# A change to a kernel

A Trainium2 kernel in raw Bass. Each change is traced through the code before it is run; then its result is given, and at the end why.

## The inputs

From the reference program:

~~~python
kernel_name = 'mk_perceiver_d2_seqx_r8_82b5a5'
~~~

The reference program's inputs, by name, type and shape:

~~~text
x: float32 [2, 128, 128]
ctx_1024: float32 [2, 2048, 128]
fside_BxSxS2_0: float32 [2, 128, 2048]
mask_1xSxS2_if1: int32 [1, 128, 2048]
mask_BxSxS2_ik1: int32 [2, 128, 2048]
L0_xattn_Wq: float32 [128, 128]
L0_xattn_bq: float32 [128]
L0_xattn_Wk: float32 [128, 128]
L0_xattn_bk: float32 [128]
L0_xattn_Wv: float32 [128, 128]
L0_xattn_bv: float32 [128]
L0_xattn_Wo: float32 [128, 128]
L0_xattn_bo: float32 [128]
L0_attn_W_write: float32 [128, 128]
L0_attn_W_read: float32 [128, 128]
L0_attn_decay: float32 []
L0_attn_log_alpha: float32 []
L0_ffn_w_gate: float32 [8, 128]
L0_ffn_w_fc: float32 [8, 64, 128]
L0_ffn_w_proj: float32 [8, 128, 64]
L1_xattn_wq_k: float32 [128, 128]
L1_xattn_wq_b: float32 [128]
L1_xattn_wk_k: float32 [128, 128]
L1_xattn_wk_b: float32 [128]
L1_xattn_wv_k: float32 [128, 128]
L1_xattn_wv_b: float32 [128]
L1_xattn_wo_k: float32 [128, 128]
L1_xattn_wo_b: float32 [128]
L1_attn_W_qkv: float32 [384, 128]
L1_attn_b_qkv: float32 [384]
L1_ffn_norm_g: float32 [128]
L1_ffn_norm_b: float32 [128]
L1_ffn_slot_g: float32 [128]
L1_ffn_slot_b: float32 [128]
L1_ffn_scale: float32 [1]
L1_ffn_slot_embeds: float32 [16, 64, 128]
L1_ffn_Wg: float32 [16, 128, 256]
L1_ffn_bg: float32 [16, 256]
L1_ffn_Wu: float32 [16, 128, 256]
L1_ffn_bu: float32 [16, 256]
L1_ffn_Wd: float32 [16, 256, 128]
L1_ffn_bd: float32 [16, 128]
~~~

## The kernel

This version passes the check below. Parts that the changes do not touch are left out, as marked.

~~~python
from contextlib import ExitStack
import concourse.bass as bass
from concourse import mybir
ALU = mybir.AluOpType
ACT = mybir.ActivationFunctionType
AX_X = mybir.AxisListType.X
F32 = mybir.dt.float32
BF16 = mybir.dt.bfloat16
I32 = mybir.dt.int32
B, N, D, T = 2, 128, 128, 2048
C = T // 128
HALF = T // 2
HEADS, DH = 16, 8
PARTS = 3
ROWS = PARTS * PARTS * DH
E0, I0 = 8, 64
E1, SLOTS, F1 = 16, 64, 256
NS = E1 * SLOTS
PAIRS = E1 // 2
EPS = 1e-5
MASKED = 1e9
CAUSAL = 1e30
FAR = 3e38
# ... lines 24 to 29 stand in the diff
S1_SCALE = float(DH) ** -0.5
# ... lines 31 to 37 stand in the diff
         ("wq1_b", 1), ("bq_self", 1), ("bk_self", 1), ("norm_g", 1), ("norm_b", 1), ("slot_g", 1), ("slot_b", 1), ("scale", 1))
SIGNALS = """
start_in first_in second_in third_in ctxt_in0 ctxt_in1 ctxr_in mask0_in mask1_in0 mask1_in1 g_in0 g_in1 slots_in wg_in wu_in wd_in bd_in
ones_set dve_chain pool_chain mask0_ready spread_ready
var_ready rstd_ready xn_ready xnt_psum xnt_ready
# ... lines 43 to 52 stand in the diff
ln_psum ln_max combine_exp ls_psum ls_max dispatch_exp dispatch_ready dt_psum dt_dve dt_act ct_psum ct_dve ct_act
sl_psum slots_ready g_psum u_psum gate_ready hmid_ready eo_psum eo_ready y_psum out_ready out_saved
""".split()
def columns(packed, names):
    views, at = {}, 0
# ... lines 58 to 61 left out
def build(nc, a, out, k_dram, q_dram):
    with ExitStack() as ctx:
        def sb(name, shape, dt=F32):
            return ctx.enter_context(nc.sbuf_tensor(name, shape, dt))
        s = {name: ctx.enter_context(nc.semaphore(name)) for name in SIGNALS}
        keys_in = [s[f"keys_in{i}"] for i in range(RING)]
        start = sb("start", [128, sum(n for _, n in START)])
        first = sb("first", [128, sum(n for _, n in FIRST)])
# ... lines 70 to 72 left out
        ident = w["ident"]
# ... lines 74 to 77 left out
        g_t = sb("g_t", [128, B, C, N])
# ... lines 79 to 83 left out
        lg = sb("lg", [128, 2, T])
        pg = sb("pg", [128, 2, T])
        pc = sb("pc", [128, 2, 512])
# ... lines 87 to 89 left out
        k_full = [pc[:, :, :].rearrange("p a n -> p (a n)"), se_t[:, :]]
        se = se_t[:, :].rearrange("p (k d) -> p k d", d=D)
        spread = sb("spread", [128, 4, 5 * PARTS * DH], BF16)
# ... lines 93 to 95 left out
        wd = g_t[:, :, :, :].rearrange("p b c n -> p (b c n)").rearrange("p (e k o) -> p e k o", e=E1, k=2)
        bd = kw[:, 2 * T:2 * T + PAIRS * D].rearrange("p (k o) -> p k o", k=PAIRS)
        weights = [t.rearrange("p (c h n) -> p c h n", c=C, h=2)
                   for t in (pg[:, :, :].rearrange("p a t -> p (a t)"), kw[:, 0:2 * T])]
        x = [w["x"].rearrange("p (b d) -> p b d", b=B)] + [sb(f"x{i}", [128, B, D])[:, :, :] for i in range(1, 6)]
        xb = sb("xb", [128, B, D])
        xn = sb("xn", [128, B, D])
        xnt = sb("xnt", [128, B, N + 2])
        stats = sb("stats", [128, 8, 6])
        mv = sb("mv", [128, 8, 2])
        ve = sb("ve", [128, 8])
# ... lines 107 to 112 stand in the diff
        q_split = sb("q_split", [128, PARTS, B * N], BF16)
        heads_sb = sb("heads_sb", [128, 256])
        cols = sb("cols", [128, 96])
        m0 = cols[:, 0:4]
        flag, nflag, bias0, m0c, den0, rinv0 = (cols[:, 4 + 2 * i:6 + 2 * i] for i in range(6))
# ... lines 118 to 126 left out
        den1 = sb("den1", [128, ITEMS])
        rinv1 = sb("rinv1", [128, ITEMS])
        router = sb("router", [128, 8, B * E0])
        versus = sb("versus", [128, 3, B * E0 * E0])
        ps = ctx.enter_context(nc.psum_tensor("ps", [128, 8, 512], F32))
        def wide(slot):
            return ps[:, 2 * slot:2 * slot + 2, :].rearrange("p a n -> p (a n)")
        combine = lg[:, 0, :].rearrange("p (b k n) -> p b k n", b=B, k=PAIRS)
        combine_t = lg[:, 1, :].rearrange("p (b k n) -> p b k n", b=B, k=PAIRS)
# ... lines 136 to 141 left out
        hid = lg[:, 0, 0:1024]
        hid_t = lg[:, 1, 0:1024].rearrange("p (b k n) -> p b k n", b=B, k=4)
# ... lines 144 to 147 left out
        def xt(b):
            return xnt[:, b, 1:N + 1]
# ... lines 150 to 152 left out
        def _(sp):
            sp.dma_start(start[:, :], a["start"]).then_inc(s["start_in"], 16)
            sp.dma_start(first[:, :], a["first"]).then_inc(s["first_in"], 16)
            sp.dma_start(ctx_t[:, 0, :], a["ctx_t"][:, 0, :]).then_inc(s["ctxt_in0"], 16)
            sp.dma_start(mask0.bitcast(I32), a["mask0"]).then_inc(s["mask0_in"], 16)
            sp.dma_start(ctx_t[:, 1, :], a["ctx_t"][:, 1, :]).then_inc(s["ctxt_in1"], 16)
            sp.dma_start(second[:, 0:sum(n for _, n in SECOND)], a["second"]).then_inc(s["second_in"], 16)
            sp.dma_start(ctx_r[:, :, :, :], a["ctx_r"]).then_inc(s["ctxr_in"], 16)
            sp.dma_start(third[:, :], a["third"]).then_inc(s["third_in"], 16)
            def load_mask(b):
                sp.dma_start(mask1[:, b, :].bitcast(I32), a["mask1"][:, b, :]).then_inc(s[f"mask1_in{b}"], 16)
            def load_group(b):
                sp.dma_start(g_t[:, b], a["g_t"][:, b]).then_inc(s[f"g_in{b}"], 16)
            def save_keys(b):
                sp.wait_ge(s["k_parts"], 2 * b + 2)
                for p in range(PARTS):
                    sp.dma_start(k_dram[b, :, p], k_parts[:, p, b, :]).then_inc(s[f"k_saved{b}"], 16)
            def load_keys(i):
                b, h = i // HEADS, i % HEADS
                if i >= RING:
                    sp.wait_ge(s["scores_psum"], 2 * (i - RING) + 2)
                sp.dma_start(keys[:, i % RING, :], k_dram[b, h].rearrange("p d t -> (p d) t").unsqueeze(0)
                             .to_broadcast([PARTS, PARTS * DH, T])).then_inc(keys_in[i % RING], 16)
# ... lines 176 to 178 left out
            sp.wait_ge(s["s0_masked"], 4)
            load_group(1)
            save_keys(0)
            sp.wait_ge(s["k_saved0"], 16 * PARTS)
# ... lines 183 to 185 left out
            def save_queries(b):
                for r in range(PARTS):
                    sp.dma_start(q_dram[r, b].rearrange("d h n -> h d n"), q_split[:, r, b * N:(b + 1) * N])                      .then_inc(s[f"q_saved{b}"], 16)
            def load_queries(b, heads, signal):
                sp.wait_ge(s[f"q_saved{b}"], 16 * PARTS)
                for r in range(PARTS):
                    sp.dma_start(queries[PARTS * DH * r:PARTS * DH * (r + 1), b, heads, :].rearrange("r h n -> r (h n)"),
                                 q_dram[r, b][:, heads].rearrange("d h n -> d (h n)").unsqueeze(0)
                                 .to_broadcast([PARTS, DH, (heads.stop - heads.start) * N])).then_inc(signal, 16)
            sp.wait_ge(s["q_parts"], PARTS)
# ... lines 196 to 198 left out
            sp.wait_ge(s["k_saved1"], 16 * PARTS)
            sp.wait_ge(s["vp_psum"], 4)
            sp.wait_ge(s["o0_psum"], 2)
# ... lines 202 to 206 left out
            for i in range(RING, ITEMS):
                load_keys(i)
                if i == RING:
                    load_queries(1, slice(0, HEADS), s["queries_in1"])
                if i % 3 == 0 and i // 3 - 2 < len(extra):
                    to, frm, signal = extra[i // 3 - 2]
                    if signal == "wd_in":
                        sp.wait_ge(s["pg_dve"], 2 * HEADS)
# ... lines 215 to 221 stand in the diff
            sp.wait_ge(s["out_saved"], 16)
        @block.gpsimd
        def _(pool):
            chain = [0]
            def link(ins):
                chain[0] += 1
                ins.then_inc(s["pool_chain"], 1)
                pool.wait_ge(s["pool_chain"], chain[0])
# ... lines 230 to 232 left out
            link(pool.memset(minus_half[:, :], -0.5))
            pool.memset(ones[:, :], 1.0).then_inc(s["ones_set"], 1)
            pool.memset(xnt[:, :, 0:1], 0.0).then_inc(s["ones_set"], 1)
            link(pool.memset(spread[:, :, :], 0.0))
            inverse_root(0)
            pool.wait_ge(s["mask0_in"], 16)
            pool.tensor_scalar(mask0, mask0.bitcast(I32), -MASKED, MASKED, ALU.mult, ALU.add).then_inc(s["mask0_ready"], 1)
            def split(kb):
# ... lines 241 to 243 left out
                pool.wait_ge(s["kp_copied"], kb + 1)
# ... lines 245 to 251 left out
            def bias_values(vb):
                b, half = vb // 2, vb % 2
                pool.wait_ge(s["v_copied"], vb + 1)
                rows = v[:, b, half * 8:half * 8 + 8, :]
                pool.tensor_tensor(rows, rows, w["wv1_b_rows"].unsqueeze(1).to_broadcast([128, 8, D]), ALU.add)\
                    .then_inc(s["v_ready"], 1)
            pool.wait_ge(s["third_in"], 16)
            pool.tensor_scalar(spread[:, :, 2 * PARTS * DH:3 * PARTS * DH].rearrange("q n (p d) -> q n p d", p=PARTS),
                               w["select"].rearrange("q (n d) -> q n d", n=4).unsqueeze(2)
                               .to_broadcast([128, 4, PARTS, DH]), 1.0, 0.0, ALU.mult, ALU.add).then_inc(s["spread_ready"], 1)
# ... lines 262 to 267 left out
            widen_mask(0)
            inverse_root(3)
            bias_values(0)
            bias_values(1)
# ... lines 272 to 278 stand in the diff
                for n, q in enumerate((1, 3)):
                    pool.wait_ge(s["pt_copied"], 2 * i + n + 1)
                    if n == 0 and i == 2:
                        pool.wait_ge(s["k_saved1"], 16 * PARTS)
                    if n == 0 and i % 2 == 0 and i >= 4:
                        pool.wait_ge(s["pv_psum"], i // 2 - 1)
                    pool.tensor_tensor(weights[i // 2 % 2][:, 4 * q:4 * q + 4, i % 2, :],
                                       pc[:, n, :].rearrange("p (c n) -> p c n", c=4), g_t[:, b, 4 * q:4 * q + 4, :], ALU.mult)\
                        .then_inc(s["pg_pool"], 1)
# ... lines 288 to 292 left out
        def _(act):
            act.wait_ge(s["first_in"], 16)
            act.activation(e1col, w["decay"], ACT.Exp, scale=-1.0).then_inc(s["decay_exp"], 1)
            act.wait_ge(s["decay_one"], 1)
            act.activation(lgam, e1col, ACT.Ln).then_inc(s["decay_log"], 1)
            act.activation(alpha, w["log_alpha"], ACT.Exp).then_inc(s["decay_exp"], 1)
            for b in range(B):
                act.wait_ge(s["s0_args"], b + 1)
                act.activation(lg[:, b, :], lg[:, b, :], ACT.Exp, bias=bias0[:, b:b + 1], scale=nflag[:, b:b + 1],
                               accum_out=den0[:, b:b + 1]).then_inc(s["s0_exp"], 1)
            act.wait_ge(s["second_in"], 16)
            act.wait_ge(s["decay_one"], 2)
            act.activation(w["steps"], w["steps"], ACT.Exp, scale=lgam).then_inc(s["decay_log"], 1)
            def copy_keys(kb):
                b, half = kb // 2, kb % 2
                act.wait_ge(s["kp_psum"], kb + 1)
                if kb >= 2:
                    act.wait_ge(s["k_parts"], kb - 1)
                act.activation(k_full[kb % 2], wide(kb % 2), ACT.Identity, bias=w["wk1_b"])
                act.activation(k_parts[:, 0, b, half * HALF:(half + 1) * HALF], wide(kb % 2), ACT.Identity,
                               bias=w["wk1_b"]).then_inc(s["kp_copied"], 1)
            def copy_values(vb):
                b, half = vb // 2, vb % 2
# ... lines 316 to 329 stand in the diff
                act.wait_ge(s["qr_psum"], g + 1)
                act.activation(queries[:, 0, 4 * g:4 * g + 4, :].rearrange("r h n -> r (h n)"), ps[0:ROWS, 4 + g, :],
                               ACT.Copy).then_inc(s["queries_ready"], 1)
            copy_queries(0)
            copy_queries(1)
            def exponentials(i):
                act.wait_ge(s["scores_masked"], 2 * i + 2)
                act.activation(ring[i % 3], ring[i % 3], ACT.Exp, bias=mn[:, 2 * (i % 3) + 1:2 * (i % 3) + 2],
                               scale=-1.0, accum_out=den1[:, i:i + 1]).then_inc(s["exp_ready"], 1)
            def copy_quarter(i, n):
# ... lines 340 to 346 stand in the diff
                    act.wait_ge(s["heads_psum"], g)
                act.activation(heads_sb[:, :], ps[:, 6, 0:256], ACT.Copy).then_inc(s["heads_copied"], 1)
            exponentials(0)
            for i in range(ITEMS):
                if i % 2 == 0 and i >= 4:
# ... lines 352 to 359 stand in the diff
            act.wait_ge(s["gain_ready"], 2)
            act.activation(se_t[:, :], wide(0), ACT.Identity, scale=sg, bias=sbias).then_inc(s["set_ready"], 1)
            act.wait_ge(s["k2_psum"], 1)
            act.activation(t1[:, :], ps[:, 5, 0:256], ACT.Identity, bias=w["bk_self"]).then_inc(s["k2_ready"], 1)
            for b in range(B):
                act.wait_ge(s["cs_masked"], b + 1)
                act.activation(lg[:, 0, b * N:(b + 1) * N], lg[:, 0, b * N:(b + 1) * N], ACT.Exp, bias=m2[:, b:b + 1],
# ... lines 367 to 373 left out
            for g in (2, 3):
                act.wait_ge(s["dt_psum"], g + 1)
                act.activation(dispatch_group(g), bank_group(g), ACT.Copy).then_inc(s["dt_act"], 1)
            for b in range(B):
                act.wait_ge(s["ln_max"], b + 1)
                act.activation(combine[:, b, :, :], wide(b).rearrange("p (k n) -> p k n", k=PAIRS), ACT.Exp,
                               bias=m_c[:, b:b + 1], accum_out=den_c[:, b:b + 1]).then_inc(s["combine_exp"], 1)
# ... lines 381 to 390 left out
            act.wait_ge(s["ct_psum"], 2)
            act.activation(combine_t[:, 1], wide(1).rearrange("p (k n) -> p k n", k=PAIRS), ACT.Copy).then_inc(s["ct_act"], 1)
# ... lines 393 to 395 left out
        def _(dve):
            chain = [0]
            def link(ins):
                chain[0] += 1
                ins.then_inc(s["dve_chain"], 1)
                dve.wait_ge(s["dve_chain"], chain[0])
            def step(ins):
                chain[0] += 1
                ins.then_inc(s["dve_chain"], 1)
            def normalise(xin, xout, k, between=None):
                for b in range(B):
                    step(dve.bn_stats(stats[:, b, :], xin[:, b, :]))
                dve.wait_ge(s["dve_chain"], chain[0])
                for b in range(B):
                    step(dve.bn_aggr(mv[:, b, :], stats[:, b, :]))
                dve.wait_ge(s["dve_chain"], chain[0])
# ... lines 412 to 416 left out
                for b in range(B):
                    dve.tensor_scalar(xout[:, b, :], xin[:, b, :], mv[:, b, 0:1], rstd[:, b:b + 1],
                                      ALU.subtract, ALU.mult).then_inc(s["xn_ready"], 1)
# ... lines 420 to 423 left out
            def fold_sources():
                dve.wait_ge(s["first_in"], 16)
                dve.tensor_tensor(t2[:, 0:1], w["bq"], w["bk"], ALU.mult).then_inc(s["fold_src"], 1)
                dve.tensor_scalar(wob[:, :], w["wo"], w["bv"], None, ALU.mult).then_inc(s["fold_src"], 1)
# ... lines 428 to 432 left out
            dve.wait_ge(s["decay_exp"], 1)
            dve.tensor_scalar(e1col, e1col, 1.0, None, ALU.add).then_inc(s["decay_one"], 1)
# ... lines 435 to 441 left out
            for b in range(B):
# ... lines 443 to 454 left out
                dve.scalar_tensor_tensor(out=bias0[:, o], in0=m0c[:, o], scalar=rowc[:, o], in1=f,
                                         op0=ALU.subtract, op1=ALU.mult).then_inc(s["s0_args"], 1)
            dve.wait_ge(s["decay_log"], 1)
            dve.tensor_scalar(lgam, lgam, -1.0, None, ALU.mult).then_inc(s["decay_one"], 1)
            link(dve.tensor_tensor(xb[:, :, :], x[0], w["bo_rows"].unsqueeze(1).to_broadcast([128, B, D]), ALU.add))
            link(dve.tensor_tensor(xb[:, :, :], xb[:, :, :],
                                   folds[:, 256:384].unsqueeze(1).to_broadcast([128, B, D]), ALU.add))
            for b in range(B):
# ... lines 463 to 466 left out
                link(dve.reciprocal(rinv0[:, b:b + 1], den0[:, b:b + 1]))
            def end_cross_attention(b):
                dve.wait_ge(s["y0_psum"], b + 1)
                link(dve.scalar_tensor_tensor(out=x[1][:, b, :], in0=ps[:, 7, b * N:(b + 1) * N],
                                              scalar=rinv0[:, b:b + 1], in1=xb[:, b, :], op0=ALU.mult, op1=ALU.add))
            for b in range(B):
                dve.wait_ge(s["o0_psum"], b + 1)
                dve.tensor_copy(t1[:, b * N:(b + 1) * N], ps[:, 6, b * N:(b + 1) * N]).then_inc(s["o0_ready"], 1)
                end_cross_attention(b)
            def zero_future():
                dve.wait_ge(s["decay_log"], 2)
# ... lines 478 to 490 stand in the diff
            link(dve.tensor_tensor(x[2][:, :, :], x[1][:, :, :], xb[:, :, :], ALU.add))
            normalise(x[2], xn, 2)
            keep_transpose(2)
            l, shifted, ex, rank, wts, gates = (router[:, i, :] for i in (0, 1, 2, 3, 4, 5))
# ... lines 495 to 497 left out
            def over_rest(t):
                return t.unsqueeze(2).to_broadcast([128, B, E0])
            dve.wait_ge(s["rl_psum"], 1)
            link(dve.tensor_copy(l, ps[:, 7, 0:16]))
            link(dve.tensor_reduce(top, by_batch(l), AX_X, ALU.max))
            dve.tensor_tensor(by_batch(shifted), by_batch(l), over_rest(top), ALU.subtract).then_inc(s["logits_max"], 1)
            me = by_batch(l).unsqueeze(3).to_broadcast([128, B, E0, E0])
            cube = [versus[:, i, :].rearrange("p (b e j) -> p b e j", b=B, e=E0) for i in range(3)]
            for b in range(B):
                other = by_batch(l)[:, b, :].unsqueeze(1).to_broadcast([128, E0, E0])
                link(dve.tensor_tensor(cube[0][:, b], other, me[:, b], ALU.is_gt))
                link(dve.tensor_tensor(cube[1][:, b], other, me[:, b], ALU.is_equal))
                link(dve.tensor_tensor(cube[1][:, b], cube[1][:, b], w["lower"].rearrange("p (e j) -> p e j", e=E0), ALU.mult))
            link(dve.tensor_tensor(versus[:, 2, :], versus[:, 0, :], versus[:, 1, :], ALU.add))
            link(dve.tensor_reduce(rank, versus[:, 2, :].rearrange("p (e j) -> p e j", j=E0), AX_X, ALU.add))
            dve.wait_ge(s["router_exp"], 1)
            link(dve.scalar_tensor_tensor(out=wts, in0=rank, scalar=1.5, in1=ex, op0=ALU.is_lt, op1=ALU.mult))
            link(dve.tensor_reduce(pair, by_batch(wts), AX_X, ALU.add))
# ... lines 516 to 529 stand in the diff
                dve.tensor_tensor(sbias, w["slot_b"], w["scale"], ALU.mult).then_inc(s["gain_ready"], 1)
            normalise(x[3], xn, 3, next_bias)
            keep_transpose(3)
            link(dve.tensor_tensor(xb[:, :, :], x[3][:, :, :], w["wo1_b_rows"].unsqueeze(1).to_broadcast([128, B, D]), ALU.add))
            dve.wait_ge(s["q1_psum"], 1)
            link(dve.tensor_scalar(t0[:, :], ps[:, 5, 0:256], w["wq1_b"], -S1_SCALE, ALU.add, ALU.mult))
            for p in range(PARTS - 1):
                dve.tensor_copy(q_split[:, p, :], t0[:, :]).then_inc(s["q_parts"], 1)
                dve.wait_ge(s["q_parts"], p + 1)
                if p == 0:
                    link(dve.tensor_tensor(t0[:, :], t0[:, :], q_split[:, p, :], ALU.subtract))
            dve.tensor_tensor(q_split[:, 2, :], t0[:, :], q_split[:, 1, :], ALU.subtract).then_inc(s["q_parts"], 1)
            def mask_scores(i, half):
                b, slot = i // HEADS, 2 * (i % 3) + half
                if i % HEADS == 0:
                    dve.wait_ge(s["mask1_ready"], b + 1)
                dve.wait_ge(s["scores_psum"], 2 * i + half + 1)
                if half == 0 and i >= 3:
                    dve.wait_ge(s["pt_psum"], 4 * (i - 2))
                if half:
                    dve.wait_ge(s["scores_masked"], 2 * i + 1)
                dve.tensor_tensor_reduce(ring[i % 3][:, half * HALF:(half + 1) * HALF], wide(half),
# ... lines 552 to 569 stand in the diff
                        dve.wait_ge(s["slots_in"], 16)
                    link(dve.bn_stats(stats[:, k, :], se[:, k, :]))
                    link(dve.bn_aggr(mv[:, k, :], stats[:, k, :]))
                    if k == 7:
                        dve.tensor_scalar(ve[:, :], mv[:, :, 1:2].rearrange("p b o -> p (b o)"), EPS, None, ALU.add)\
                           .then_inc(s["var_ready"], 1)
                elif k >= 10:
                    dve.wait_ge(s["rstd_ready"], 5)
                    for t in range(2 * (k - 10), 2 * (k - 10) + 2):
                        dve.tensor_scalar(se[:, t, :], se[:, t, :], mv[:, t, 0:1], rstd[:, t:t + 1],
                                          ALU.subtract, ALU.mult).then_inc(s["se_ready"], 1)
            mask_scores(0, 0)
            mask_scores(0, 1)
# ... lines 583 to 595 stand in the diff
            link(dve.reciprocal(rinv1[:, :], den1[:, :]))
            dve.wait_ge(s["heads_psum"], ITEMS // 2)
            dve.tensor_tensor(t0[:, :].rearrange("p (i d) -> p i d", d=DH), ps[:, 6, 256:512].rearrange("p (i d) -> p i d", d=DH),
                              rinv1[:, :].unsqueeze(2).to_broadcast([128, ITEMS, DH]), ALU.mult).then_inc(s["at_ready"], 1)
            dve.wait_ge(s["att_psum"], 1)
            dve.tensor_copy(t1[:, :], ps[:, 4, 0:256]).then_inc(s["att_ready"], 1)
            dve.wait_ge(s["wo_psum"], 1)
            link(dve.tensor_tensor(x[4][:, :, :].rearrange("p b d -> p (b d)"), ps[:, 5, 0:256],
                                   xb[:, :, :].rearrange("p b d -> p (b d)"), ALU.add))
# ... lines 605 to 607 left out
            dve.tensor_scalar(t0[:, :], ps[:, 7, 0:256], w["bq_self"], -S0_SCALE, ALU.add, ALU.mult).then_inc(s["q2_ready"], 1)
            dve.wait_ge(s["cs_psum"], 1)
            for b in range(B):
                dve.tensor_tensor_reduce(lg[:, 0, b * N:(b + 1) * N], ps[:, 4, b * N:(b + 1) * N], w["future"], 1.0, FAR,
                                         ALU.add, ALU.min, m2[:, b:b + 1]).then_inc(s["cs_masked"], 1)
            dve.wait_ge(s["v2_psum"], 1)
            dve.tensor_tensor(t2[:, :].rearrange("p (b n) -> p b n", b=B), ps[:, 3, 0:256].rearrange("p (b n) -> p b n", b=B),
                              w["bv_rows"].unsqueeze(1).to_broadcast([128, B, D]), ALU.add).then_inc(s["v2_ready"], 1)
            dve.wait_ge(s["pst_psum"], 1)
            dve.tensor_copy(t1[:, :], ps[:, 5, 0:256]).then_inc(s["pst_ready"], 1)
# ... lines 618 to 624 left out
            dve.tensor_scalar(t0[:, :], ps[:, 6, 0:256], w["norm_g"], w["norm_b"], ALU.mult, ALU.add).then_inc(s["xft_ready"], 1)
# ... lines 626 to 642 left out
            def combine_maximum(b):
                dve.wait_ge(s["ln_psum"], b + 1)
                dve.tensor_reduce(m_c[:, b:b + 1], wide(b), AX_X, ALU.max, negate=True).then_inc(s["ln_max"], 1)
# ... lines 646 to 653 left out
            for n in range(2):
                dve.wait_ge(s["sl_psum"], n + 1)
                dve.tensor_copy(slots_t[:, n * PAIRS:(n + 1) * PAIRS, :, :].rearrange("p e b n -> p b e n"),
                                wide(2 + n).rearrange("p (b e n) -> p b e n", b=B, e=PAIRS)).then_inc(s["slots_ready"], 1)
            dve.wait_ge(s["combine_exp"], 2)
            link(dve.reciprocal(rinv_c, den_c))
            dve.wait_ge(s["bd_in"], 16)
            def by_gate(e):
# ... lines 662 to 664 left out
                for k in range(2):
                    dve.wait_ge(s["gate_ready"], 2 * e + k + 1)
                    dve.scalar_tensor_tensor(out=hmid[:, e % 4, k, :], in0=ps[:, 6 + e % 2, k * 128:(k + 1) * 128],
                                             scalar=w["bu"][:, 2 * e + k:2 * e + k + 1], in1=gate_h[:, e % 2, k, :],
                                             op0=ALU.add, op1=ALU.mult).then_inc(s["hmid_ready"], 1)
            def add_down_bias(p):
                dve.wait_ge(s["eo_psum"], p + 1)
                if p >= 2:
# ... lines 673 to 682 stand in the diff
                by_gate(2 * p + 1)
            add_down_bias(PAIRS - 1)
            dve.wait_ge(s["y_psum"], PAIRS)
            for b in range(B):
                dve.scalar_tensor_tensor(out=x[4][:, b, :], in0=ps[:, b, 0:128], scalar=rinv_c[:, b:b + 1],
                                         in1=x[5][:, b, :], op0=ALU.mult, op1=ALU.add).then_inc(s["out_ready"], 1)
        @block.tensor
        def _(pe):
            mm, tp = pe.matmul, pe.transpose
            def transpose_rows(k, ready, src=xn):
                for b in range(B):
                    pe.wait_ge(s["xn_ready"], ready + b + 1)
                    ins = tp(ps[:, 6, b * N:(b + 1) * N], src[:, b, :], ident)
                ins.then_inc(s["xnt_psum"], 1)
            def keep_busy(n, bank):
                for _ in range(n):
                    mm(ps[:, bank, 0:128], ones[:, :], ones[:, :], start=True, stop=True)
# ... lines 700 to 708 left out
            mm(ps[:, 7, 386:387], ones[:, :], t2[:, 0:1], start=True, stop=True).then_inc(s["fold_psum"], 1)
# ... lines 710 to 714 left out
            mm(ps[:, 4, 0:256], folds[:, 0:128], xt2, start=True, stop=True).then_inc(s["qp_psum"], 1)
# ... lines 716 to 729 left out
            def project_keys(kb):
                b, half = kb // 2, kb % 2
                if kb < 2:
                    pe.wait_ge(s["s0_masked"], 3 + kb)
                else:
                    pe.wait_ge(s["kp_copied"], kb - 1)
# ... lines 736 to 739 left out
            def project_values(vb):
                b, half = vb // 2, vb % 2
                if vb < 2:
                    pe.wait_ge(s["kp_copied"], 3 + vb)
                else:
                    pe.wait_ge(s["v_copied"], vb - 1)
# ... lines 746 to 769 left out
            def project_context(b):
                pe.wait_ge(s["o0_ready"], b + 1)
                mm(ps[:, 7, b * N:(b + 1) * N], t1[:, b * N:(b + 1) * N], folds[:, 128:256], start=True, stop=True)\
# ... lines 773 to 779 left out
                weigh_context(0, q)
                transpose_first(1, q)
            project_context(0)
            for q in range(4):
# ... lines 784 to 794 stand in the diff
            ins.then_inc(s["st_psum"], 1)
# ... lines 796 to 806 stand in the diff
            pe.wait_ge(s["xnt_ready"], 3)
            for b in range(B):
                ins = mm(ps[:, 7, b * E0:(b + 1) * E0], xt(b), w["wgate_t"], start=True, stop=True)
            ins.then_inc(s["rl_psum"], 1)
            for b in range(B):
                ins = mm(ps[:, 4 + b, :], xt(b), w["wfc_t"], start=True, stop=True)
# ... lines 813 to 830 stand in the diff
            pe.wait_ge(s["third_in"], 16)
            mm(ps[:, 5, 0:256], w["wq1"], xt2, start=True, stop=True).then_inc(s["q1_psum"], 1)
            project_values(3)
            def spread_queries(g):
                rows = slice(32 * g, 32 * g + 32)
                for j in range(4):
                    for r in range(PARTS):
# ... lines 838 to 840 left out
                        ins = mm(ps[0:ROWS, 4 + g, j * N:(j + 1) * N], spread[rows, j, at:at + ROWS],
                                 q_split[rows, r, 0:N], start=(r == 0), stop=(r == PARTS - 1))
                ins.then_inc(s["qr_psum"], 1)
            def scores(i, half):
                b, h = i // HEADS, i % HEADS
                if half == 0:
# ... lines 847 to 851 left out
                    if i == HEADS // 2:
                        pe.wait_ge(s["queries_in0"], 16 * PARTS)
                    if i == HEADS:
                        pe.wait_ge(s["queries_in1"], 16 * PARTS)
                if i >= 1:
                    pe.wait_ge(s["scores_masked"], 2 * i + half - 1)
                for n in range(2):
                    at = half * HALF + n * 512
                    ins = mm(ps[:, 2 * half + n, :], queries[:, b, h, :], keys[:, i % RING, at:at + 512],
# ... lines 861 to 871 stand in the diff
                    c = 4 * q + n
                    ins = tp(ps[:, bank, n * 128:(n + 1) * 128], ring[i % 3][:, c * 128:(c + 1) * 128], ident)
                ins.then_inc(s["pt_psum"], 1)
            def weigh_values(g, q):
                i = 2 * g
                b, h = i // HEADS, i % HEADS
                if q == 0 and h == 0:
# ... lines 879 to 885 stand in the diff
                             weights[g % 2][:, c, :, :].rearrange("p h n -> p (h n)"), start=(q == 0), stop=(q == 3))
                if q == 3:
                    ins.then_inc(s["pv_psum"], 1)
            def gather_heads(g):
                pe.wait_ge(s["heads_copied"], g + 1)
                for n in range(2):
                    i = 2 * g + n
                    ins = mm(ps[:, 6, 256 + i * DH:256 + (i + 1) * DH], heads_sb[:, n * 128:(n + 1) * 128],
                             w["select"][:, (i % 4) * DH:(i % 4 + 1) * DH], start=True, stop=True)
                ins.then_inc(s["heads_psum"], 1)
# ... lines 896 to 946 left out
            mm(ps[:, 7, 0:256], w["wqkv_t"][:, 0:128], xt2, start=True, stop=True).then_inc(s["q2_psum"], 1)
            mm(ps[:, 5, 0:256], w["wqkv_t"][:, 128:256], xt2, start=True, stop=True).then_inc(s["k2_psum"], 1)
# ... lines 949 to 979 left out
            def transpose_dispatch(g):
                pe.wait_ge(s["dispatch_ready"], g + 1)
                for t in range(4):
                    ins = tp(ps[:, 4 + g, t * 128:(t + 1) * 128], dispatch_t[:, 4 * g + t, :], ident)
                ins.then_inc(s["dt_psum"], 1)
# ... lines 985 to 1005 left out
            def down(p):
# ... lines 1007 to 1009 left out
                for b in range(B):
                    for k in range(2):
                        for j in range(2):
                            e = 2 * p + j
                            ins = mm(ps[64 * j:64 * j + 64, 2 + p % 2, b * N:(b + 1) * N],
                                     hmid[:, e % 4, k, b * SLOTS:(b + 1) * SLOTS], wd[:, e, k, :], start=(k == 0), stop=(k == 1))
                ins.then_inc(s["eo_psum"], 1)
            def back(p):
                pe.wait_ge(s["eo_ready"], p + 1)
                for b in range(B):
                    ins = mm(ps[:, b, 0:128], combine_t[:, b, p, :], eo[:, p % 2, b, :], start=(p == 0), stop=(p == PAIRS - 1))
                ins.then_inc(s["y_psum"], 1)
            combine_logits(0)
            transpose_dispatch(0)
# ... lines 1024 to 1033 stand in the diff
                pe.wait_ge(s[name], 32)
# ... lines 1035 to 1048 stand in the diff
            down(0)
            up(3)
            for p in range(1, PAIRS):
                if p + 1 < PAIRS:
# ... lines 1053 to 1055 left out
                if p + 1 < PAIRS:
                    up(2 * p + 3)
            back(PAIRS - 1)
def kernel(**inputs):
# ... lines 1060 to 1069 left out
    e, o = np.arange(E0)[:, None], np.arange(E0)[None, :]
# ... lines 1071 to 1076 left out
    parts = {
        "ident": np.eye(128, dtype=f), "x": i["x"].transpose(1, 0, 2).reshape(N, B * D),
        "wq_t": i["L0_xattn_Wq"].T, "wk_t": i["L0_xattn_Wk"].T, "wv_t": i["L0_xattn_Wv"].T, "wo": i["L0_xattn_Wo"],
        "bo_rows": rows(i["L0_xattn_bo"]), "bq": col(i["L0_xattn_bq"]), "bk": col(i["L0_xattn_bk"]),
        "bv": col(i["L0_xattn_bv"]), "decay": rows(i["L0_attn_decay"]), "log_alpha": rows(i["L0_attn_log_alpha"]),
# ... lines 1082 to 1088 stand in the diff
        "wq1": i["L1_xattn_wq_k"], "wo1": i["L1_xattn_wo_k"], "wo1_b_rows": rows(i["L1_xattn_wo_b"]),
        "wqkv_t": i["L1_attn_W_qkv"].T, "bv_rows": rows(qkv_b[256:384]),
        "future": np.where(p > j, f(CAUSAL), f(0)).astype(f), "select": select.reshape(128, 4 * DH),
        "norm_g_rows": rows(i["L1_ffn_norm_g"]), "norm_b_rows": rows(i["L1_ffn_norm_b"]),
        "bg": i["L1_ffn_bg"].reshape(2 * E1, 128).T, "bu": i["L1_ffn_bu"].reshape(2 * E1, 128).T,
# ... lines 1094 to 1098 left out
    arrays = {
        "start": np.concatenate([parts[n] for n, _ in START], axis=1),
        "first": np.concatenate([parts[n] for n, _ in FIRST], axis=1),
        "second": np.concatenate([parts[n] for n, _ in SECOND], axis=1),
        "third": np.concatenate([parts[n] for n, _ in THIRD], axis=1),
        "ctx_t": c.transpose(2, 0, 1), "ctx_r": c.reshape(B, C, 128, D).transpose(2, 0, 1, 3),
        "g_t": i["fside_BxSxS2_0"].reshape(B, N, C, 128).transpose(3, 0, 2, 1),
# ... lines 1106 to 1123 left out
~~~

## The check

Each version is built for the chip and then run in the instruction-level simulator with its race detector on. The run must end, and the outputs must be finite and agree with the reference within bounds. A version can fail by a data race, a semaphore race, a deadlock, NaN or inf, wrong values, a read of memory that it has not written, or a refusal by the build. The simulator fills memory that was never written with NaN and refuses most reads of bytes that still belong to an earlier tile. The race detector takes semaphore waits and drains, with what follows from them, as order. Queue order serves between TensorE's matmuls and transposes, except in the row-tile case below; on another engine it does not order a compute instruction's write after an earlier compute instruction's read, whatever the distance. It also counts as data races, when nothing orders them, two engines on one PSUM bank and 32-partition quadrant, reads included; two matmuls from different row tiles of one tiling mode into one bank and quadrant; and two Pool instructions in which different Q7 cores both read or both write the same 16 partitions, the cores being counted from each operand's start partition. A wait on an engine's compute instruction covers its earlier compute instructions. Most reads of SBUF or PSUM bytes last written under another tensor's name are refused, padding included.

## Change 1, to the kernel above

~~~diff
--- before.py
+++ after.py
@@ -24,6 +24,8 @@
 ITEMS = B * HEADS
 WARM_UP = 10
 F0, F1, F2, F3, F4, F5 = 2,2,2,8,2,10
+QUARTER_BANKS = (4, 5, 4, 7)
+LATE = ITEMS - 2
 SE_ITEM = 18
 RING = 4
 S0_SCALE = float(D) ** -0.5
@@ -31,7 +33,7 @@
 START = (("ident", 128), ("x", B * D))
 FIRST = (("wq_t", 128), ("wk_t", 128), ("wv_t", 128), ("wo", 128), ("bo_rows", 128),
          ("bq", 1), ("bk", 1), ("bv", 1), ("decay", 1), ("log_alpha", 1), ("wk1_b", 1))
-SECOND = (("wk1", 128), ("wv1", 128), ("steps", 128), ("causal", 128), ("ww_t", 128), ("wr_t", 128),
+SECOND = (("wk1", 128), ("wv1", 128), ("steps", 128), ("causal", 128), ("ww", 128), ("wr_t", 128),
           ("wgate_t", E0), ("lower", E0 * E0), ("wfc_t", E0 * I0), ("wproj_t", E0 * I0))
 THIRD = (("wv1_b_rows", 128), ("wq1", 128), ("wo1", 128), ("wo1_b_rows", 128), ("wqkv_t", 384), ("bv_rows", 128), ("future", 128),
          ("select", 4 * DH), ("norm_g_rows", 128), ("norm_b_rows", 128), ("bg", 2 * E1), ("bu", 2 * E1),
@@ -43,10 +45,10 @@
 fold_src fold_psum fold_ready qp_psum qp_ready row_psum xb_ready
 mask1_ready s0_psum s0_masked s0_args s0_exp pt0_psum pt0_ready o0_psum o0_ready y0_psum x_ready
 kp_psum kp_copied k_parts k_saved0 k_saved1 keys_in0 keys_in1 keys_in2 keys_in3 vp_psum v_copied v_ready
-decay_exp decay_one decay_log v0_psum v0_ready st_psum sm_ready rd_psum rd_ready ro_psum
-h0_psum rl_psum logits_max router_exp gates_ready gelu0_ready hw_ready ht_psum ht_ready f0_psum
+decay_exp decay_one decay_log rw_psum rw_ready v0_psum v0_ready st_psum sm_ready ro_psum
+h0_psum rl_psum logits_max router_exp gates_ready gelu0_ready hw_ready ht_psum ht_dve ht_act f0_psum
 q1_psum q_parts qr_psum queries_ready q_saved0 q_saved1 queries_in0 queries_in1
-scores_psum scores_masked exp_ready pt_psum pt_copied pg_dve pg_pool pv_psum heads_copied heads_psum
+scores_psum scores_masked exp_ready pt_psum pt_copied pg_dve pg_pool pg_late pv_psum heads_copied heads_psum
 at_ready att_psum att_ready wo_psum
 q2_psum k2_psum v2_psum q2_ready k2_ready v2_ready gain_ready cs_psum cs_masked cs_exp pst_psum pst_ready ys_psum
 se_rstd se_ready se_psum set_ready xf_ready xft_ready
@@ -107,6 +109,7 @@
         rstd = sb("rstd", [128, 8])
         folds = sb("folds", [128, 388])
         wob = sb("wob", [128, 128])
+        write_read = sb("write_read", [128, 128])
         t0 = sb("t0", [128, B * N])
         t1 = sb("t1", [128, B * N])
         t2 = sb("t2", [128, B * N])
@@ -215,7 +218,8 @@
                         sp.wait_ge(s["pg_pool"], 2 * HEADS)
                     sp.dma_start(to, frm).then_inc(s[signal], 16)
             sp.wait_ge(s["pg_dve"], 2 * ITEMS)
-            sp.wait_ge(s["pg_pool"], 2 * ITEMS)
+            sp.wait_ge(s["pg_pool"], 2 * LATE)
+            sp.wait_ge(s["pg_late"], 2 * (ITEMS - LATE))
             sp.dma_start(wd[:, half_e[1]], a["wd"][:, half_e[1]]).then_inc(s["wd_in"], 16)
             sp.wait_ge(s["out_ready"], 2)
             sp.dma_start(out.rearrange("b n d -> n b d"), x[4]).then_inc(s["out_saved"], 16)
@@ -272,7 +276,7 @@
             bias_values(2)
             bias_values(3)
             widen_mask(1)
-            for i in range(ITEMS):
+            for i in range(LATE):
                 b = i // HEADS
                 if i % HEADS == 0:
                     pool.wait_ge(s[f"g_in{b}"], 16)
@@ -316,14 +320,23 @@
                 act.wait_ge(s["vp_psum"], vb + 1)
                 act.activation(v[:, b, half * 8:half * 8 + 8, :].rearrange("p c d -> p (c d)"), wide(vb % 2), ACT.Copy)\
                    .then_inc(s["v_copied"], 1)
-            for kb in range(4):
-                copy_keys(kb)
+            copy_keys(0)
+            copy_keys(1)
+            act.wait_ge(s["rw_psum"], 1)
+            act.activation(write_read[:, :], ps[:, 5, 0:128], ACT.Copy).then_inc(s["rw_ready"], 1)
+            act.wait_ge(s["v0_psum"], 1)
+            act.activation(t0[:, :], ps[:, 7, 0:256], ACT.Copy).then_inc(s["v0_ready"], 1)
+            copy_keys(2)
+            copy_keys(3)
             act.wait_ge(s["logits_max"], 1)
             act.activation(router[:, 2, :], router[:, 1, :], ACT.Exp).then_inc(s["router_exp"], 1)
             act.wait_ge(s["h0_psum"], 1)
             act.activation(hid, ps[:, 4:6, :].rearrange("p a n -> p (a n)"), ACT.Gelu).then_inc(s["gelu0_ready"], 1)
-            for vb in range(3):
-                copy_values(vb)
+            copy_values(0)
+            copy_values(1)
+            act.wait_ge(s["ht_psum"], 2)
+            act.activation(lg[:, 1, 512:1024], ps[:, 7, :], ACT.Copy).then_inc(s["ht_act"], 1)
+            copy_values(2)
             act.activation(scratch, alpha, ACT.Exp)
             copy_values(3)
             def copy_queries(g):
@@ -340,7 +353,7 @@
                 act.wait_ge(s["pt_psum"], 4 * i + 2 * n + 2)
                 if i > 0:
                     act.wait_ge(s["pg_pool"], 2 * (i - 1) + n + 1)
-                act.activation(pc[:, n, :], ps[:, 7 if n else 5, :], ACT.Copy).then_inc(s["pt_copied"], 1)
+                act.activation(pc[:, n, :], ps[:, QUARTER_BANKS[2 * n + 1], :], ACT.Copy).then_inc(s["pt_copied"], 1)
             def copy_heads(g):
                 act.wait_ge(s["pv_psum"], g + 1)
                 if g:
@@ -352,8 +365,9 @@
                     copy_heads(i // 2 - 2)
                 if i + 1 < ITEMS:
                     exponentials(i + 1)
-                copy_quarter(i, 0)
-                copy_quarter(i, 1)
+                if i < LATE:
+                    copy_quarter(i, 0)
+                    copy_quarter(i, 1)
             copy_heads(ITEMS // 2 - 2)
             copy_heads(ITEMS // 2 - 1)
             act.wait_ge(s["se_psum"], 1)
@@ -478,13 +492,9 @@
                 link(dve.tensor_tensor(w["steps"], w["steps"], w["causal"], ALU.mult))
             normalise(x[1], xn, 1, zero_future)
             keep_transpose(1)
-            dve.wait_ge(s["v0_psum"], 1)
-            dve.tensor_copy(t0[:, :], ps[:, 7, 0:256]).then_inc(s["v0_ready"], 1)
             dve.wait_ge(s["st_psum"], 1)
             dve.tensor_tensor(t1[:, :].rearrange("p (b n) -> p b n", b=B), ps[:, 4, 0:256].rearrange("p (b n) -> p b n", b=B),
                               w["steps"].unsqueeze(1).to_broadcast([128, B, N]), ALU.mult).then_inc(s["sm_ready"], 1)
-            dve.wait_ge(s["rd_psum"], 1)
-            dve.tensor_copy(t2[:, :], ps[:, 5, 0:256]).then_inc(s["rd_ready"], 1)
             dve.wait_ge(s["ro_psum"], 1)
             link(dve.scalar_tensor_tensor(out=xb[:, :, :].rearrange("p b d -> p (b d)"), in0=ps[:, 6, 0:256], scalar=alpha,
                                           in1=xn[:, :, :].rearrange("p b d -> p (b d)"), op0=ALU.mult, op1=ALU.add))
@@ -516,14 +526,16 @@
             link(dve.reciprocal(pair, pair))
             link(dve.tensor_tensor(by_batch(gates), by_batch(wts), over_rest(pair), ALU.mult))
             dve.wait_ge(s["gelu0_ready"], 1)
-            dve.tensor_tensor(hid.rearrange("p (g i) -> p g i", i=I0), hid.rearrange("p (g i) -> p g i", i=I0),
-                              gates.unsqueeze(2).to_broadcast([128, B * E0, I0]), ALU.mult).then_inc(s["hw_ready"], 1)
-            for b in range(B):
-                dve.wait_ge(s["ht_psum"], b + 1)
-                dve.tensor_copy(lg[:, 1, b * 512:(b + 1) * 512], ps[:, 6 + b, :]).then_inc(s["ht_ready"], 1)
-            dve.wait_ge(s["f0_psum"], 1)
-            link(dve.tensor_tensor(x[3][:, :, :].rearrange("p b d -> p (b d)"), ps[:, 4, 0:256],
-                                   x[2][:, :, :].rearrange("p b d -> p (b d)"), ALU.add))
+            for b in range(B):
+                h = hid[:, b * 512:(b + 1) * 512].rearrange("p (g i) -> p g i", i=I0)
+                dve.tensor_tensor(h, h, gates[:, b * E0:(b + 1) * E0].unsqueeze(2).to_broadcast([128, E0, I0]), ALU.mult)\
+                   .then_inc(s["hw_ready"], 1)
+            dve.wait_ge(s["ht_psum"], 1)
+            dve.tensor_copy(lg[:, 1, 0:512], ps[:, 6, :]).then_inc(s["ht_dve"], 1)
+            for b in range(B):
+                dve.wait_ge(s["f0_psum"], b + 1)
+                step(dve.tensor_tensor(x[3][:, b, :], ps[:, 4 + b, 0:128], x[2][:, b, :], ALU.add))
+            dve.wait_ge(s["dve_chain"], chain[0])
             dve.wait_ge(s["third_in"], 16)
             def next_bias():
                 dve.tensor_tensor(sg, w["slot_g"], w["scale"], ALU.mult).then_inc(s["gain_ready"], 1)
@@ -552,18 +564,18 @@
                                          mask1[:, b, half * HALF:(half + 1) * HALF], 1.0,
                                          mn[:, slot - 1:slot] if half else FAR, ALU.add, ALU.min, mn[:, slot:slot + 1])\
                    .then_inc(s["scores_masked"], 1)
-            def by_group(i, n):
-                q = 2 * n
+            def by_group(i, q):
                 if i % HEADS == 0:
                     dve.wait_ge(s[f"g_in{i // HEADS}"], 16)
                 dve.wait_ge(s["pt_psum"], 4 * i + q + 1)
-                if n == 0 and i == 2:
+                if q == 0 and i == 2:
                     dve.wait_ge(s["k_saved1"], 16 * PARTS)
-                if n == 0 and i % 2 == 0 and i >= 4:
+                if q == 0 and i % 2 == 0 and i >= 4:
                     dve.wait_ge(s["pv_psum"], i // 2 - 1)
                 dve.tensor_tensor(weights[i // 2 % 2][:, 4 * q:4 * q + 4, i % 2, :],
-                                  ps[:, 4, :].rearrange("p (c n) -> p c n", c=4), g_t[:, i // HEADS, 4 * q:4 * q + 4, :], ALU.mult)\
-                   .then_inc(s["pg_dve"], 1)
+                                  ps[:, QUARTER_BANKS[q], :].rearrange("p (c n) -> p c n", c=4),
+                                  g_t[:, i // HEADS, 4 * q:4 * q + 4, :], ALU.mult)\
+                   .then_inc(s["pg_late" if q % 2 else "pg_dve"], 1)
             def slot_embeddings(k):
                 if k < 8:
                     if k == 0:
@@ -583,13 +595,15 @@
             mask_scores(1, 0)
             mask_scores(1, 1)
             for n in range(2):
-                by_group(0, n)
+                by_group(0, 2 * n)
                 mask_scores(2, n)
             for i in range(1, ITEMS):
                 for n in range(2):
                     if i + 2 < ITEMS:
                         mask_scores(i + 2, n)
-                    by_group(i, n)
+                    by_group(i, 2 * n)
+                    if i >= LATE:
+                        by_group(i, 2 * n + 1)
                 if i >= SE_ITEM:
                     slot_embeddings(i - SE_ITEM)
             dve.wait_ge(s["exp_ready"], ITEMS)
@@ -673,10 +687,10 @@
                     dve.wait_ge(s["y_psum"], p - 1)
                 dve.tensor_tensor(eo[:, p % 2], ps[:, 2 + p % 2, 0:256].rearrange("p (b n) -> p b n", b=B),
                                   bd[:, p, :].unsqueeze(1).to_broadcast([128, B, D]), ALU.add).then_inc(s["eo_ready"], 1)
+            dve.wait_ge(s["ct_psum"], 1)
+            dve.tensor_copy(combine_t[:, 0], wide(0).rearrange("p (k n) -> p k n", k=PAIRS)).then_inc(s["ct_dve"], 1)
             by_gate(0)
             by_gate(1)
-            dve.wait_ge(s["ct_psum"], 1)
-            dve.tensor_copy(combine_t[:, 0], wide(0).rearrange("p (k n) -> p k n", k=PAIRS)).then_inc(s["ct_dve"], 1)
             for p in range(1, PAIRS):
                 by_gate(2 * p)
                 add_down_bias(p - 1)
@@ -784,11 +798,13 @@
                 weigh_context(1, q)
             project_keys(1)
             project_context(1)
+            mm(ps[:, 5, 0:128], w["ww"], w["wr_t"], start=True, stop=True).then_inc(s["rw_psum"], 1)
             project_keys(2)
             transpose_rows(1, 2)
             pe.wait_ge(s["xnt_ready"], 2)
-            for b in range(B):
-                ins = mm(ps[:, 7, b * N:(b + 1) * N], xt(b), w["ww_t"], start=True, stop=True)
+            pe.wait_ge(s["rw_ready"], 1)
+            for b in range(B):
+                ins = mm(ps[:, 7, b * N:(b + 1) * N], xt(b), write_read[:, :], start=True, stop=True)
             ins.then_inc(s["v0_psum"], 1)
             for b in range(B):
                 ins = mm(ps[:, 4, b * N:(b + 1) * N], xnt[:, b, 0:N], xt(b), start=True, stop=True)
@@ -796,11 +812,7 @@
             pe.wait_ge(s["v0_ready"], 1)
             pe.wait_ge(s["sm_ready"], 1)
             for b in range(B):
-                ins = mm(ps[:, 5, b * N:(b + 1) * N], t0[:, b * N:(b + 1) * N], t1[:, b * N:(b + 1) * N], start=True, stop=True)
-            ins.then_inc(s["rd_psum"], 1)
-            pe.wait_ge(s["rd_ready"], 1)
-            for b in range(B):
-                ins = mm(ps[:, 6, b * N:(b + 1) * N], t2[:, b * N:(b + 1) * N], w["wr_t"], start=True, stop=True)
+                ins = mm(ps[:, 6, b * N:(b + 1) * N], t1[:, b * N:(b + 1) * N], t0[:, b * N:(b + 1) * N], start=True, stop=True)
             ins.then_inc(s["ro_psum"], 1)
             project_keys(3)
             transpose_rows(2, 4)
@@ -813,18 +825,18 @@
             ins.then_inc(s["h0_psum"], 1)
             project_values(0)
             project_values(1)
-            pe.wait_ge(s["hw_ready"], 1)
-            for b in range(B):
+            for b in range(B):
+                pe.wait_ge(s["hw_ready"], b + 1)
                 for k in range(4):
                     at = b * 512 + k * 128
                     ins = tp(ps[:, 6 + b, k * 128:(k + 1) * 128], lg[:, 0, at:at + 128], ident)
                 ins.then_inc(s["ht_psum"], 1)
             for b in range(B):
-                pe.wait_ge(s["ht_ready"], b + 1)
+                pe.wait_ge(s["ht_act" if b else "ht_dve"], 1)
                 for k in range(4):
-                    ins = mm(ps[:, 4, b * N:(b + 1) * N], hid_t[:, b, k, :], w["wproj_t"][:, k * 128:(k + 1) * 128],
+                    ins = mm(ps[:, 4 + b, 0:N], hid_t[:, b, k, :], w["wproj_t"][:, k * 128:(k + 1) * 128],
                              start=(k == 0), stop=(k == 3))
-            ins.then_inc(s["f0_psum"], 1)
+                ins.then_inc(s["f0_psum"], 1)
             project_values(2)
             transpose_rows(3, 6)
             pe.wait_ge(s["xnt_ready"], 4)
@@ -861,11 +873,13 @@
                              start=True, stop=True)
                 ins.then_inc(s["scores_psum"], 1)
             def transpose_quarter(i, q):
-                bank = (4, 5, 4, 7)[q]
+                bank = QUARTER_BANKS[q]
                 if q == 0:
                     pe.wait_ge(s["exp_ready"], i + 1)
                 if bank == 4 and (i or q):
                     pe.wait_ge(s["pg_dve"], 2 * i + q // 2)
+                elif bank != 4 and i > LATE:
+                    pe.wait_ge(s["pg_late"], 2 * (i - 1 - LATE) + q // 2 + 1)
                 elif bank != 4 and i:
                     pe.wait_ge(s["pt_copied"], 2 * (i - 1) + q // 2 + 1)
                 for n in range(4):
@@ -879,7 +893,12 @@
                     pe.wait_ge(s["v_ready"], 2 * b + 2)
                 if q == 0 and g:
                     pe.wait_ge(s["heads_copied"], g)
-                pe.wait_ge(s["pg_pool" if q % 2 else "pg_dve"], 2 * (i + 1) + q // 2 + 1)
+                if q % 2 == 0:
+                    pe.wait_ge(s["pg_dve"], 2 * (i + 1) + q // 2 + 1)
+                elif i < LATE:
+                    pe.wait_ge(s["pg_pool"], 2 * (i + 1) + q // 2 + 1)
+                else:
+                    pe.wait_ge(s["pg_late"], 2 * (i + 1 - LATE) + q // 2 + 1)
                 for j in range(4):
                     c = 4 * q + j
                     ins = mm(ps[32 * j:32 * j + 32, 6, 0:256], v[:, b, c, 32 * (h // 4):32 * (h // 4) + 32],
@@ -1024,10 +1043,10 @@
             transpose_dispatch(1)
             combine_logits(1)
             transpose_dispatch(2)
+            transpose_dispatch(3)
             pe.wait_ge(s["xf_ready"], 1)
             pe.wait_ge(s["dt_dve"], 2)
             fill_slots(0)
-            transpose_dispatch(3)
             pe.wait_ge(s["dt_act"], 2)
             fill_slots(1)
             for name in ("wg_in", "wu_in", "wd_in"):
@@ -1035,14 +1054,14 @@
             pe.wait_ge(s["slots_ready"], 1)
             up_gate(0)
             up_gate(1)
+            pe.wait_ge(s["combine_exp"], 2)
+            for b in range(B):
+                for k in range(PAIRS):
+                    ins = tp(ps[:, 2 * b + k // 4, (k % 4) * 128:(k % 4 + 1) * 128], combine[:, b, k, :], ident)
+                ins.then_inc(s["ct_psum"], 1)
             pe.wait_ge(s["slots_ready"], 2)
             up_linear(0)
             up_linear(1)
-            pe.wait_ge(s["combine_exp"], 2)
-            for b in range(B):
-                for k in range(PAIRS):
-                    ins = tp(ps[:, 2 * b + k // 4, (k % 4) * 128:(k % 4 + 1) * 128], combine[:, b, k, :], ident)
-                ins.then_inc(s["ct_psum"], 1)
             up(2)
             pe.wait_ge(s["ct_dve"], 1)
             pe.wait_ge(s["ct_act"], 1)
@@ -1082,7 +1101,7 @@
         "wk1": i["L1_xattn_wk_k"], "wk1_b": col(i["L1_xattn_wk_b"]), "wv1": i["L1_xattn_wv_k"],
         "wv1_b_rows": rows(i["L1_xattn_wv_b"]),
         "steps": np.maximum(p - 1 - j, 0).astype(f), "causal": (p > j).astype(f),
-        "ww_t": i["L0_attn_W_write"].T, "wr_t": i["L0_attn_W_read"].T,
+        "ww": i["L0_attn_W_write"], "wr_t": i["L0_attn_W_read"].T,
         "wgate_t": i["L0_ffn_w_gate"].T, "lower": rows((o < e).astype(f).reshape(-1)),
         "wfc_t": i["L0_ffn_w_fc"].reshape(E0 * I0, D).T,
         "wproj_t": i["L0_ffn_w_proj"].transpose(0, 2, 1).reshape(4, 128, D).transpose(1, 0, 2).reshape(128, 4 * D),
~~~

### Trace

1. The hunks, in order.
- Constants: `QUARTER_BANKS = (4, 5, 4, 7)` and `LATE = 30`.
- `SECOND`: `ww_t` becomes `ww`, same width.
- Semaphores: `rd_psum`, `rd_ready` and `ht_ready` leave. `rw_psum`, `rw_ready`, `ht_dve`, `ht_act` and `pg_late` come.
- New SBUF tensor `write_read` (512 bytes per partition).
- SP: the last `wd` load waits `pg_pool` 60 and `pg_late` 4.
- Pool: the group loop runs 30 items.
- ACT: copies of bank 5 to `write_read` and bank 7 to `t0` between `copy_keys(1)` and `copy_keys(2)`; bank 7 to `lg[:, 1, 512:1024]` after `copy_values(1)`; `copy_quarter` only below item 30.
- DVE: the v0 and rd copies go; gating and the `x[3]` addition are per batch; `by_group` takes q and handles all four quarters of items 30 and 31; the `combine_t[:, 0]` copy moves before `by_gate(0)`.
- PE: product `ww`/`wr_t` into bank 5; v0 from `write_read`; ro from `t1`, `t0`; f0 in banks 4 and 5; new quarter waits; `transpose_dispatch(3)` and the combine transposes move earlier.
- Host: `ww` is untransposed.

2. Does the retention algebra hold? A matmul gives `lhsT.T @ rhs`. Before: v = xn·Wwᵀ; rd = vᵀ·t1; ro = rdᵀ·Wrᵀ = t1ᵀ·xn·Wwᵀ·Wrᵀ. Now bank 5 holds `ww`ᵀ·`wr_t` = Wwᵀ·Wrᵀ, v0 = xn·(Wwᵀ·Wrᵀ), and ro has `t1` stationary and `t0` moving: t1ᵀ·v0, [n, d]. These are the same product, with output slices still `b*N`.

3. Is bank 5 free and are the weights loaded at the rw matmul? It follows `project_keys(1)`, which uses `wk1` from the same `second` load. The body that waits is left out, but `wk1` cannot be read earlier than `second_in`. Cross-attention's transposed quarters were evacuated before the last `weigh_context(1, q)` could consume them, in bodies left out. The PE then waits `rw_ready` before v0, so h0's later write to bank 5 follows ACT's read.

4. Can ACT's new waits close a cycle? `rw_psum` needs `project_context(1)`, hence `o0_ready` 2 from DVE, which needs nothing after `copy_keys(1)`. `v0_psum` needs `project_keys(2)`, which waits `kp_copied` 1 (already given), then `transpose_rows(1, 2)` and `xnt_ready` 2. That needs the first-layer normalisation on DVE, whose `zero_future` waits `decay_log` 2, issued by ACT before any key copy. It also needs Pool's `inverse_root(1)`. If Pool did `split(2)` first, that would wait `kp_copied` 3, now behind `v0_psum`, and the kernel would hang. Pool's order there is left out. The printed lines show no such order, so this remains a possibility without evidence.

5. Are `t0`, bank 7 and bank 4 ordered? ACT writes `t0` after `v0_psum`, which covers earlier PE reads of it. The PE waits `v0_ready` and `sm_ready` before ro. DVE next writes `t0` after `q1_psum`, a later PE instruction, so both ACT's write and ro's read precede it. Bank 7 is next written by the router logits, after the PE's `v0_ready` wait. Bank 6 for ro: its transposes were read before `xnt_ready` 2. DVE's dropped waits guarded only the dropped copies; `ro_psum` still guards its `xb` update.

6. The gating. For b=0, `hid[:, 0:512]` viewed [128, 8, 64] times `gates[:, 0:8]` broadcast; for b=1, 512:1024 with gates 8:16. That matches the old `(g i)` order. The PE waits `hw_ready` 1 for bank 6 and 2 for bank 7. DVE copies bank 6 after `ht_psum` 1 while the PE writes bank 7: different banks. ACT copies bank 7 after `ht_psum` 2 into columns 512 to 1023, exactly `hid_t[:, 1]`.

7. Does ACT reach that copy? `copy_values(0)` and `(1)` wait `vp_psum` 1 and 2. `project_values(0)` and `(1)` stand before the ht transposes and need `kp_copied` 3 and 4, already given. `copy_values(2)` waits `vp_psum` 3, issued after f0, and now follows the copy. No cycle.

8. f0: b=0 waits `ht_dve` 1 and fills bank 4; b=1 waits `ht_act` 1 and fills bank 5. Gelu's reads of both banks precede `hw_ready`. Is DVE's read of bank 4 unordered with the second group? That group is in bank 5, so no collision. `f0_psum` reaches 1 then 2, as `b + 1` asks. The two `step` additions are followed by `dve.wait_ge(s["dve_chain"], chain[0])` before `normalise` reads `x[3]`. The PE next writes bank 5 at q1 after `xnt_ready` 4, downstream of both reads.

9. Quarter counts. Item 0: q=1 has no reuse wait. Item 15, q=3: `pt_copied` 2·14+2 = 30, item 14's second copy. Item 30: `i > LATE` is false, so q=1 and q=3 wait `pt_copied` 59 and 60, which ACT reaches at item 29. Item 31 waits `pg_late` 1 and 2, given by `by_group(30, 1)` and `by_group(30, 3)`. Bank 4 keeps `pg_dve` 60, 61, 62, 63. DVE's order 0, 1, 2, 3 matches the `pt_psum` numbering 121 to 124: q=2 waits `pg_dve` 61, given before DVE blocks on q=1, whose transpose does not need q=2. No cycle.

10. Consumers. `weigh_values` with g=14 has i=28 and waits `pg_pool` 59 and 60, exactly Pool's final total. g=15 has i=30 and waits `pg_late` 3 and 4, out of a total of 4, and `pg_dve` 63 and 64. SP's 64, 60 and 4 are all reachable and cover every reader of `g_t`.

11. Does DVE's odd-quarter write to `weights[1]` at item 30 race with group 13's use? `by_group(30, 0)` waits `pv_psum` 14 first on the same queue. The PE had waited for Pool's group 13 writes before that increment, so both the old write and the reads are ordered. The operands are one PSUM and one SBUF tensor, legal for VectorE: the Trainium skill's PSUM page allows it at most one PSUM tensor input.

12. Heads: ACT reaches `copy_heads(14)` after `exponentials(31)`. It waits `pv_psum` 15 and `heads_psum` 14; neither needs ACT's removed copies. After the loop the PE has waited `pg_late` 4, so banks 5 and 7 are free of DVE reads.

13. `transpose_dispatch(3)` writes bank 7 and waits `dispatch_ready` 4. `fill_slots(0)` produces `sl_psum` 1, which DVE first awaits in its later slots loop, so it does not feed `dispatch_ready`. The producer's body is left out. ACT still copies groups 2 and 3 before `fill_slots(1)`.

14. Combine transposes write banks 0 to 3 after `combine_exp` 2, the last readers of `wide(0)` and `wide(1)`. DVE's wait for `ct_psum` 1 comes before `by_gate(0)`, while the PE issues those transposes before `up_linear(0)`, with no dependence on `hmid_ready`. Is `slots_t` overwritten by the earlier `combine_t`? Later `up` calls read slots after the combine copies in the earlier version too, so likely they share no bytes. `back` and `down` follow `ct_dve` and `ct_act`. DVE's copy touches banks 0 and 1 while the PE fills 2 and 3.

15. Weighing: no printed line gives a fault. The riskiest new access is DVE taking bank 5 and 7 quarters at items 30 and 31, closed by `pe.wait_ge(s["pg_late"], 2 * (i - 1 - LATE) + q // 2 + 1)` and the `pv_psum` wait. What remains is a hang through Pool's unseen order in step 4. A pass is expected.

Verdict before the run: it passes the check (chance of passing: 85 in 100).

### Result

The version passed the check.

## Why change 1 passed

A near version failed with a data race:

~~~text
RaceCondition: Single-core race (core 0)
WRITE(g_t) without proper synchronization with prior op READ(g_t) which is Pool instruction #94, but this WRITE is only synchronized with Pool instructions through #93. The current op is SDMA packets on HWDGE queue of SP (qSPDynamicHW) engines 0,1,2,3,4,5,6,7,8,9,10,11,12,13,14,15 (#69 on engine 0).
Prior Instruction I-360 :  PL TensorTensor wait:S[pt_copied]>=60 out=[dt.float32@pg_set+3200:[[4096, 128], [256, 4], [1, 128]]] in=[dt.float32@pc_set+512:[[1024, 128], [1, 512]], dt.float32@g_t_set+3584:[[4096, 128], [1, 512]]] op=AluOpType.mult  update:S[pg_pool]++1
[cut]
~~~

From that version to this one:

~~~diff
--- before.py
+++ after.py
@@ -219,4 +219,5 @@
                     sp.dma_start(to, frm).then_inc(s[signal], 16)
             sp.wait_ge(s["pg_dve"], 2 * ITEMS)
+            sp.wait_ge(s["pg_pool"], 2 * LATE)
             sp.wait_ge(s["pg_late"], 2 * (ITEMS - LATE))
             sp.dma_start(wd[:, half_e[1]], a["wd"][:, half_e[1]]).then_inc(s["wd_in"], 16)
~~~

The near version broke at SP's last `wd` load. `wd` is a view of `g_t`, so `sp.dma_start(wd[:, half_e[1]], ...)` overwrites what DVE and Pool multiply by. The change splits these readers over three semaphores. Pool stops after item 29 with `pg_pool` at 60, DVE's even quarters end at `pg_dve` 64, and its odd quarters of items 30 and 31 end at `pg_late` 4. The load must be ordered after all of these readers.

The near version lacked `sp.wait_ge(s["pg_pool"], 2 * LATE)`. Its message names the Pool read left open: `pt_copied`>=60, input `g_t_set+3584` (2048 + 12·128, batch 1, quarter 3), output `pg_set+3200` (12·256 + 128, slot 0, odd item). That is item 29, quarter 3, the instruction that brings `pg_pool` to 60.

DVE's late quarters never wait for Pool's last product. `weigh_values` with g=14, q=3 waits `pg_pool` 60, but that evidently reaches SP through neither DVE count; likely only q=1's wait for 59 does, which fits "through #93".

The deciding rule, from the check and the message, is that a DMA's write needs order, by semaphore waits or drains and what follows from them, after every earlier compute read of the same bytes. A near version on a chip: not run.

The trace in hindsight. The forecast was right. Step 10 decided it: SP's counts of 64, 60 and 4 are the final totals and cover all readers of `g_t`, as the near version's failure confirms for the 60. It did not ask whether `pg_late` alone would imply Pool's last read; the message shows it does not. Step 15 put the greatest risk on the late PSUM quarters instead, which the code also closes. Steps 3, 4, 13 and 14 leaned on left-out lines. The pass settles step 4's open hang through Pool's unseen order, and step 13's `dispatch_ready` doubt, for the simulator.

To carry over. When the last rounds of a shared loop move from one engine to another with its own semaphore, check that a DMA reusing the operand's memory waits for the final count of each engine that read it, including the one that now stops early.
